# A change to a kernel

A Trainium2 kernel in raw Bass. Each change is traced through the code before it is run; then its result is given, and at the end why.

## The inputs

From the reference program:

~~~python
kernel_name = 'mk_xattn_seq_d4_seqx_r8_47b00c'
~~~

The reference program's inputs, by name, type and shape:

~~~text
x: float32 [16, 56, 256]
ctx_1024: float32 [16, 1500, 128]
pos_1xS: int32 [1, 56]
mask_BxS2_bk0: bool [16, 1500]
mask_BxS_ik0: int32 [16, 56]
L0_xattn_W_mem: float32 [256, 128]
L0_xattn_W_gate: float32 [256, 512]
L0_xattn_b_gate: float32 [256]
L0_xattn_norm_w: float32 [256]
L1_xattn_ln_q_g: float32 [256]
L1_xattn_ln_q_b: float32 [256]
L1_xattn_Wq: float32 [256, 1024]
L1_xattn_Wkv: float32 [128, 2048]
L1_xattn_Wo: float32 [1024, 256]
L1_xattn_attn_gate: float32 [1]
L1_xattn_ln_ff_g: float32 [256]
L1_xattn_ln_ff_b: float32 [256]
L1_xattn_W1: float32 [256, 1024]
L1_xattn_W2: float32 [1024, 256]
L1_xattn_ff_gate: float32 [1]
L2_xattn_ln_in_w: float32 [256]
L2_xattn_ln_post_attn_w: float32 [256]
L2_xattn_ln_post_cross_w: float32 [256]
L2_xattn_v_qkv: float32 [256, 768]
L2_xattn_l_qkv: float32 [256, 768]
L2_xattn_v_dense: float32 [256, 256]
L2_xattn_l_dense: float32 [256, 256]
L2_xattn_cq_w: float32 [256, 128]
L2_xattn_ckv_w: float32 [128, 256]
L2_xattn_cdense_w: float32 [128, 256]
L2_xattn_v_gate: float32 [256, 688]
L2_xattn_v_up: float32 [256, 688]
L2_xattn_v_down: float32 [688, 256]
L2_xattn_l_gate: float32 [256, 688]
L2_xattn_l_up: float32 [256, 688]
L2_xattn_l_down: float32 [688, 256]
L3_xattn_ln_q_g: float32 [256]
L3_xattn_ln_q_b: float32 [256]
L3_xattn_Wq: float32 [256, 1024]
L3_xattn_Wkv: float32 [128, 2048]
L3_xattn_Wo: float32 [1024, 256]
L3_xattn_attn_gate: float32 [1]
L3_xattn_ln_ff_g: float32 [256]
L3_xattn_ln_ff_b: float32 [256]
L3_xattn_W1: float32 [256, 1024]
L3_xattn_W2: float32 [1024, 256]
L3_xattn_ff_gate: float32 [1]
~~~

## The kernel

This version passes the check below. Parts that the changes do not touch are left out, as marked.

~~~python
import numpy as np
import concourse.bass as bass
from concourse import mybir
from concourse.alu_op_type import AluOpType as ALU
from contextlib import ExitStack
F32 = mybir.dt.float32
F32R = mybir.dt.float32r
BF16 = mybir.dt.bfloat16
U8 = mybir.dt.uint8
I32 = mybir.dt.int32
ACT = mybir.ActivationFunctionType
AX = mybir.AxisListType
B, S, D, C, KEYS = 16, 56, 256, 128, 1500
PAD = 64
NT = B * PAD // 128
HEADS = 16
HQ = HEADS * S
RT = HQ // 128
KP, KT = 125, 12
CH = 3
CHK = KEYS // CH
DH = 64
INNER = HEADS * DH
FF = 4 * D
HD2, CHD = 16, 8
II = 688
IT = [(i, min(128, II - i)) for i in range(0, II, 128)]
VECTORS = [f"L{l}_{n}" for l in (1, 3) for n in ("ln_q_g", "ln_q_b", "ln_ff_g", "ln_ff_b")] + [
    "L2_ln_in_w", "L2_ln_post_attn_w", "L2_ln_post_cross_w"]
BIG = 3.3895313892515355e38
HALF = B // 2
class Tally:
    def __init__(self, handle):
        self.handle, self.count = handle, 0
class Point:
    def __init__(self, tally, value, loop=None):
        self.tally, self.value, self.loop = tally, value, loop
class Loop:
    def __init__(self, trips, tallies):
        self.trips, self.at_start, self.per = trips, {s: s.count for s in tallies}, {}
    def close(self):
        for s, c in self.at_start.items():
            self.per[s] = s.count - c
            s.count += (self.trips - 1) * self.per[s]
class Queue:
    def __init__(self, tally, step):
        self.step = step
        self.items, self.stack, self.tally, self.held, self.loop = [], [], tally, [], None
        self.last = None
    def do(self, fn, *waits, tally=None, by=1, quiet=False, apart=False):
        waits = self.held + list(waits)
        self.held = []
        s = None if quiet else (tally or self.tally)
        if s:
            s.count += by
        self.items.append((fn, [w for w in waits if w], s, by, apart))
        p = Point(s, s.count, self.loop) if s else None
        if p:
            self.last = p
        return p
    def wait(self, *points):
        self.held += list(points)
def emit(eng, items, step):
    def write(items, it, loop):
        waited = {}
        for item in items:
            if isinstance(item[0], Loop):
# ... lines 68 to 70 left out
                continue
            fn, waits, s, by, apart = item
            need, on_register = {}, False
            for w in waits:
# ... lines 75 to 82 left out
            for (sig, per), value in need.items():
                if waited.get((sig, per), -1) >= value:
                    continue
                waited[(sig, per)] = value
                eng.wait_ge(sig.handle, it * per + value if per else value)
                on_register = on_register or (per and loop is not None)
            if on_register and apart:
# ... lines 90 to 96 left out
class Program:
    def __init__(self, nc, ctx):
        self.nc, self.ctx, self.tallies = nc, ctx, []
        self.pe, self.act, self.dve, self.pool, self.sp = (
            Queue(self.tally(n), self.tally(n + "_step")) for n in ("s_pe", "s_act", "s_dve", "s_pool", "s_sp"))
        self.queues = [self.pe, self.act, self.dve, self.pool, self.sp]
        self.psum = [ctx.enter_context(nc.psum_tensor(f"bank{i}", [128, 512], F32)) for i in range(8)]
        self.bank_free = [None] * 8
        self.next_bank = 0
    def tally(self, name):
        s = Tally(self.ctx.enter_context(self.nc.semaphore(name)))
        self.tallies.append(s)
        return s
    def sbuf(self, name, width, dt=F32, scope=None):
        return (scope or self.ctx).enter_context(self.nc.sbuf_tensor(name, [128, width], dt))[:, :]
    def join(self, *more):
        last = [q.last for q in self.queues[:4]]
        for q in self.queues[:4]:
            q.wait(*last, *more)
        return last
    def bank(self):
        i = self.next_bank
        self.next_bank = (i + 1) % 8
        return i, self.psum[i], self.bank_free[i]
    def open_loop(self, trips):
        loop = Loop(trips, self.tallies)
        for q in self.queues:
            q.stack.append(q.items)
            q.items, q.loop = [], loop
        return loop
    def close_loop(self, loop):
        loop.close()
        for q in self.queues:
            body, q.items = q.items, q.stack.pop()
            q.items.append((loop, body))
            q.loop = None
def view(ap, dims, **sizes):
    return ap.rearrange(dims, **sizes)
def build(nc, io, out):
    ctx = ExitStack()
    with ctx:
        p = Program(nc, ctx)
        pe, act, dve, pool, sp = p.queues
        X = p.sbuf("x_nat", NT * D).rearrange("p (t d) -> p t d", t=NT)
        QO_flat = p.sbuf("q_and_o", B * HQ)
        QO = QO_flat.rearrange("p (b r) -> p b r", b=B)
        kt_raw = p.sbuf("ctx_T", KEYS)
        kn_raw = p.sbuf("ctx_nat", KT * C)
        mask_raw = p.sbuf("mask_bytes", KEYS, U8)
        value_w = p.sbuf("value_weights", INNER)
        ident = p.sbuf("ident", 128)
        vecs = p.sbuf("vectors", 2 * len(VECTORS))
        gates = p.sbuf("gates", 4)
        mv = p.sbuf("stats", NT * 6).rearrange("p (t s) -> p t s", t=NT)
        mean_var = p.sbuf("mean_var", NT * 2).rearrange("p (t s) -> p t s", t=NT)
        st = p.sbuf("row_stats", 8 * NT).rearrange("p (a t) -> p a t", t=NT)
        expert = p.sbuf("expert", 2 * NT).rearrange("p (a t) -> p a t", t=NT)
        rope = p.sbuf("rope", 2 * HD2)
        causal = p.sbuf("causal", S)
        head8 = p.sbuf("head8", HEADS)
        head16 = p.sbuf("head16", 8)
        mx = p.sbuf("row_max", 2 * 8).rearrange("p (a c) -> p a c", a=2)
        self_st = p.sbuf("self_stats", 3 * 16).rearrange("p (k c) -> p k c", k=3)
        dense = ExitStack()
        XT = p.sbuf("x_T", 4 * B * PAD, scope=dense).rearrange("p (k n) -> p k n", k=4)
        A = p.sbuf("area", 12 * B * PAD, scope=dense)
        W = p.sbuf("weights", 10240, scope=dense)
        small = p.sbuf("small", 640, scope=dense)
        dense.close()
        l0_p_T = [A[:, i * 3072:(i + 1) * 3072].rearrange("p (k c) -> p k c", k=KT) for i in range(2)]
        l0_scores = [A[:, 6144 + i * KEYS:6144 + (i + 1) * KEYS] for i in range(2)]
        l0_zeros = A[:, 9144:9144 + KEYS]
        att = ExitStack()
        def parts(name, width):
            return [[p.sbuf(f"{name}_{part}{i}", width, F32R, scope=att) for i in range(2)]
                    for part in ("high", "low")]
        KTs, KNs, QSs = parts("keys_T", KEYS), parts("keys_nat", KT * C), parts("q_stage", 256)
        PTs = [[x.rearrange("p (k c) -> p k c", k=KT) for x in both] for both in parts("p_T", KT * 256)]
        SB = [p.sbuf(f"scores{i}", KEYS, scope=att) for i in range(2)]
        MB = [p.sbuf(f"mask{i}", KEYS, BF16, scope=att) for i in range(2)]
        att.close()
        s_const = p.tally("s_const")
        s_w = {n: p.tally(f"s_w_{n}") for n in ("l0", "l0b", "l1a", "l1b", "l2a", "l2b", "l3a", "l3b")}
        s_out = p.tally("s_out")
        def load(dst, src, sig, *waits):
            return sp.do(lambda e, it: e.dma_start(dst, src), *waits, tally=sig, by=16)
        def vec(name, k):
            c = 2 * VECTORS.index(name) + k
            return vecs[:, c:c + 1]
        L0W = W[:, 8192:10240]
        w_mem = L0W[:, 0:2 * C].rearrange("p (k c) -> p k c", k=2)
        w_memT = L0W[:, 256:512]
        w_gateT = L0W[:, 512:1536].rearrange("p (k n) -> p k n", k=4)
        b_gate = L0W[:, 1536:1792]
        norm_w = L0W[:, 1792:2048]
        x0T = XT[:, 0:2, :].rearrange("p k (b q) -> p k b q", b=B)
        load(w_mem, io["W_mem"].rearrange("(k p) c -> p k c", p=128), s_w["l0"])
        load(XT[:, 0:2, :], io["xT"], s_w["l0"])
        load(ident, io["ident"], s_w["l0"])
        def gated_names(l):
            return {n: f"L{l}_{n}" for n in ("ln_q_g", "ln_q_b", "ln_ff_g", "ln_ff_b")}
        ctx_rows = io["ctx"].rearrange("b (p k) c -> b p (k c)", p=KP)
        def memory_attention(tag, per_trip, units, groups, q_src, dest, kt_buf, kn_buf, copy_q, peel):
            nb, U, G = per_trip, len(units), len(groups)
            sp.wait(*[q.last for q in p.queues[:4]])
            trips = B // nb
            kt_sig = [p.tally(f"s_{tag}_kt{i}") for i in range(nb)]
            kn_sig = [p.tally(f"s_{tag}_kn{i}") for i in range(nb)]
            s_q = p.tally(f"s_{tag}_q")
            s_sc = p.tally(f"s_{tag}_scores")
            s_mx = p.tally(f"s_{tag}_max")
            s_ex = p.tally(f"s_{tag}_exp")
            s_nm = p.tally(f"s_{tag}_norm")
            s_rc = p.tally(f"s_{tag}_recip")
            s_nx = p.tally(f"s_{tag}_negmax")
            s_tr = p.tally(f"s_{tag}_transposed")
            s_ea = p.tally(f"s_{tag}_evac_act")
            s_ed = p.tally(f"s_{tag}_evac_dve")
            s_pv = p.tally(f"s_{tag}_sums")
            s_ov = p.tally(f"s_{tag}_o_out")
            group_of, col_of = {}, {}
            for g, (us, _, _) in enumerate(groups):
                for n, u in enumerate(us):
                    group_of[u], col_of[u] = g, 128 * n
            last_unit = {b: max(u for u in range(U) for x in units[u] if x[2] == b) for b in range(nb)}
            first_unit = {b: min(u for u in range(U) for x in units[u] if x[2] == b) for b in range(nb)}
            last_group = {b: max(g for g in range(G) for x in groups[g][2] if x[0] == b)
                          for b in range(nb)}
            rows_free = {b: groups[last_group[b]][1][-1] - U for b in range(nb)}
            def trip(depth, drain, carried, loop, index):
                now, missed, first = {}, set(), depth == 0
                def at(name, i):
                    if (name, i) in now:
                        return now[(name, i)]
                    if (name, i) in carried:
                        c = carried[(name, i)]
                        return Point(c.tally, c.value, loop) if loop else c
                    missed.add((name, i))
                    return None
                def loads(b):
                    def batch(it):
                        return index(it) * nb + b
                    scores_done = at("scores", last_unit[b] - U)
                    now[("kt", b)] = sp.do(
                        lambda e, it: e.dma_start(
                            kt_buf(b), io["ctxT"][bass.ds(batch(it), 1)].rearrange("o c k -> (o c) k")),
                        scores_done, tally=kt_sig[b], by=16, apart=True)
                def load_rows(b):
                    def batch(it):
                        return index(it) * nb + b
                    sums_done = at("sums", last_group[b] - G)
                    for lo, hi in ((0, 112), (112, KP)):
                        now[("kn", b)] = sp.do(
                            lambda e, it, lo=lo, hi=hi: e.dma_start(
                                kn_buf(b)[lo:hi, :],
                                ctx_rows[bass.ds(batch(it), 1), lo:hi, :]
                                .rearrange("o p n -> (o p) n")),
                            sums_done, tally=kn_sig[b], by=16, apart=True)
                def stage(b):
                    now[("q", b)] = pool.do(
                        lambda e, it: copy_q(e, b, index(it)),
                        at("scores", last_unit[b] - U), tally=s_q)
                def scores(u):
                    for c in range(CH):
                        for n, (row, m, b, q0) in enumerate(units[u]):
                            now[("scores", u)] = now[("scores%d" % c, u)] = pe.do(
                                lambda e, it, c=c, row=row, m=m, b=b, q0=q0: e.matmul(
                                    p.psum[c][row:row + m, 0:CHK], q_src(b)[:, q0:q0 + m],
                                    kt_buf(b)[:, c * CHK:(c + 1) * CHK], start=True, stop=True),
                                at("kt", b), at("q", b), at("max%d" % c, u - 1),
                                tally=s_sc)
                def maxima(u):
                    for c in range(CH):
                        now[("max", u)] = now[("max%d" % c, u)] = dve.do(
                            lambda e, it, c=c: e.tensor_tensor_reduce(
                                out=l0_scores[u % 2][:, c * CHK:(c + 1) * CHK], in0=p.psum[c][:, 0:CHK],
                                in1=l0_zeros[:, c * CHK:(c + 1) * CHK], scale=1.0, scalar=-BIG,
                                op0=ALU.add, op1=ALU.max, accum_out=mx[:, u % 2, c:c + 1]),
                            at("scores%d" % c, u),
                            at("transposed", u - 2), at("exp", u - 2), tally=s_mx, apart=True)
                    now[("negmax", u)] = dve.do(
                        lambda e, it: e.tensor_reduce(mx[:, u % 2, 3:4], mx[:, u % 2, 0:3], AX.X,
                                                      ALU.max, negate=True),
                        now[("max", u)], tally=s_nx)
                def exponentials(u):
                    now[("exp", u)] = act.do(
                        lambda e, it: e.activation(l0_scores[u % 2], l0_scores[u % 2], ACT.Exp,
                                                   bias=mx[:, u % 2, 3:4],
                                                   accum_out=mx[:, u % 2, 4:5]),
                        at("negmax", u), tally=s_ex)
                def normalise(u):
                    now[("recip", u)] = dve.do(
                        lambda e, it: e.reciprocal(mx[:, u % 2, 5:6], mx[:, u % 2, 4:5]),
                        at("exp", u), tally=s_rc)
                    now[("norm", u)] = dve.do(
                        lambda e, it: e.tensor_scalar(l0_scores[u % 2], l0_scores[u % 2], mx[:, u % 2, 5:6], None,
                                                      ALU.mult),
                        now[("recip", u)], tally=s_nm)
                def transposes(u):
                    for c in range(CH):
                        for k in range(4):
                            x = pe.do(
                                lambda e, it, c=c, k=k: e.transpose(
                                    p.psum[3 + c][0:KP, 128 * k:128 * k + 128],
                                    l0_scores[u % 2][:, (4 * c + k) * KP:(4 * c + k + 1) * KP], ident),
                                at("norm", u), at("evac%d" % c, u - 1),
                                tally=s_tr, quiet=(k < 3))
                        now[("transposed", u)] = now[("transposed%d" % c, u)] = x
                def evacuate(u, c):
                    g = group_of[u % U]
                    gi = g if u >= 0 else g - G
                    dst = l0_p_T[g % 2][0:KP, 4 * c:4 * c + 4, col_of[u % U]:col_of[u % U] + 128]
                    src = p.psum[3 + c][0:KP, :].rearrange("p (k r) -> p k r", k=4)
                    if c < 2:
                        fn, q, s = (lambda e, it: e.copy(dst, src)), act, s_ea
                    else:
                        fn, q, s = (lambda e, it: e.tensor_copy(dst, src)), dve, s_ed
                    now[("evac%d" % c, u)] = q.do(fn, at("transposed%d" % c, u), at("sums", gi - 2),
                                                  tally=s)
                def sums(g, part, parts):
                    us, _, work = groups[g % G]
                    todo = [(k, w) for w in work for k in range(KT)]
                    n = len(todo)
                    for i in range(n * part // parts, n * (part + 1) // parts):
                        k, (b, c0, width, o0) = todo[i]
                        bi, ui = b + (g // G) * nb, us[-1] + (g // G) * U
                        x = pe.do(
                            lambda e, it, k=k, b=b, c0=c0, width=width, o0=o0: e.matmul(
                                p.psum[6 + g % 2][:, o0:o0 + width], kn_buf(b)[0:KP, k * C:(k + 1) * C],
                                l0_p_T[g % 2][0:KP, k, c0:c0 + width], start=(k == 0), stop=(k == KT - 1)),
                            at("kn", bi), at("evac0", ui), at("evac1", ui), at("evac2", ui),
                            at("o_out", g - 2), tally=s_pv, quiet=(i < n - 1))
                    if part == parts - 1:
                        now[("sums", g)] = x
                def o_out(g):
                    work = groups[g % G][2]
                    width = max(o0 + w for _, _, w, o0 in work)
                    back = -(g // G)
                    now[("o_out", g)] = dve.do(
                        lambda e, it: e.tensor_copy(dest(g % G, index(it) - back),
                                                    p.psum[6 + g % 2][:, 0:width]),
                        at("sums", g), tally=s_ov)
                def in_slot(s):
                    for g, (_, slots, _) in enumerate(groups):
                        for n, x in enumerate(slots):
                            for back in range(min(depth, 2) + 1):
                                if x == s + back * U:
                                    yield g - back * G, n, len(slots)
                def out_in_slot(s):
                    for g, (_, slots, _) in enumerate(groups):
                        for back in range(min(depth, 2) + 1):
                            if slots[-1] + 1 == s + back * U:
                                yield g - back * G
                slots_here = max(x[1][-1] for x in groups) + 2 - U if drain else U
                if not drain:
                    for b in range(nb):
                        loads(b)
                        if first or rows_free[b] < 0:
                            load_rows(b)
                for s in range(slots_here):
                    if not drain:
                        for b in range(nb):
                            if first_unit[b] == s:
                                stage(b)
                        scores(s)
                        maxima(s)
                        exponentials(s)
                    for g, part, parts in in_slot(s):
                        if g < 0 or not drain:
                            sums(g, part, parts)
                    for b in range(nb):
                        if not (first or drain) and rows_free[b] == s:
                            load_rows(b)
                    for g in out_in_slot(s):
                        if g < 0 or not drain:
                            o_out(g)
                    if not drain:
                        normalise(s)
                    if (s == 0 and not first) or (s > 0 and not drain):
                        transposes(s - 1)
                        for c in range(CH):
                            evacuate(s - 1, c)
                return now, missed
            def shifted(now):
                size = {"q": nb, "kt": nb, "kn": nb, "sums": G, "o_out": G}
                return {(n, i - size.get(n, U)): v for (n, i), v in now.items()}
            carried = {}
            for j in range(peel):
                before = carried
                now, _ = trip(j, False, carried, None, lambda it, j=j: j)
                carried = {**{(n, i - {"q": nb, "kt": nb, "kn": nb, "sums": G,
                                       "o_out": G}.get(n, U)): v for (n, i), v in before.items()},
                           **shifted(now)}
            loop = p.open_loop(trips - peel)
            now, missed = trip(peel, False, carried, loop, lambda it: it + peel)
            p.close_loop(loop)
            after = shifted(now)
            for key, point in after.items():
                assert key not in missed, key
                if key in carried:
                    assert point.value == carried[key].value + loop.per[point.tally], key
            trip(trips, True, after, None, lambda it: trips)
            p.join()
        raw_free = {"kt": None, "kn": None, "mask": None}
        GROUPS = [[2 * g + n for n in range(2) if 2 * g + n < RT] for g in range((RT + 1) // 2)]
        NG = len(GROUPS)
        def cross_attention(tag, masked):
            nb, U, G, trips = 2, 2 * RT, 2 * NG, B // 2
            s_ktl, s_knl, s_ml = (p.tally(f"s_{tag}_{n}_loaded") for n in ("keysT", "keys", "mask"))
            s_kt, s_kn, s_mb, s_q = (p.tally(f"s_{tag}_{n}") for n in ("keysT", "keys", "mask", "q"))
            s_sc, s_mx, s_nx = (p.tally(f"s_{tag}_{n}") for n in ("scores", "max", "negmax"))
            s_ex, s_rc, s_nm = (p.tally(f"s_{tag}_{n}") for n in ("exp", "recip", "norm"))
            s_tr, s_eh, s_el = (p.tally(f"s_{tag}_{n}") for n in ("transposed", "high", "low"))
            s_pv, s_ov = (p.tally(f"s_{tag}_{n}") for n in ("sums", "o_out"))
            size = {"scores": U, "max": U, "negmax": U, "exp": U, "recip": U, "norm": U,
                    "transposed": U, "high": U, "low": U, "sums": G, "o_out": G, "q": G}
            slots_of = [[3 + u for u in us] for us in GROUPS]
            kn_slots = range(3, 3 + CH)
            def shifted(now):
                return {(n, i - size.get(n.rstrip("012"), nb)): v for (n, i), v in now.items()}
            def trip(carried, loop, index, kind):
                now, missed = {}, set()
                def at(name, i):
                    if (name, i) in now:
                        return now[(name, i)]
                    if (name, i) in carried:
                        c = carried[(name, i)]
                        return Point(c.tally, c.value, loop) if loop else c
                    missed.add((name, i))
                    return None
                def batch(it, v):
                    return bass.ds(index(it) * nb + v, 1)
                def load_kt(v):
                    now[("kt_raw", v)] = sp.do(
                        lambda e, it: e.dma_start(
                            kt_raw, io["ctxT"][batch(it, v)].rearrange("o c k -> (o c) k")),
                        at("kt2", v - 1), raw_free["kt"] if kind == "start" else None,
                        tally=s_ktl, by=16, apart=True)
                def load_kn(v):
                    for lo, hi in ((0, 112), (112, KP)):
                        now[("kn_raw", v)] = sp.do(
                            lambda e, it, lo=lo, hi=hi: e.dma_start(
                                kn_raw[lo:hi, :],
                                ctx_rows[batch(it, v), lo:hi, :].rearrange("o p n -> (o p) n")),
                            at("kn2", v - 1), raw_free["kn"] if kind == "start" else None,
                            tally=s_knl, by=16, apart=True)
                def load_mask(v):
                    if masked:
                        now[("mask_raw", v)] = sp.do(
                            lambda e, it: e.dma_start(
                                mask_raw, io["mask"][batch(it, v), :].to_broadcast([128, KEYS])),
                            at("mask", v - 1), raw_free["mask"] if kind == "start" else None,
                            tally=s_ml, by=16, apart=True)
                def cut(high, low, src, sig, *waits, moving=False):
                    if moving:
                        h = pool.do(lambda e, it: e.tensor_copy(high, src(it)), *waits, tally=sig)
                    else:
                        h = pool.do(lambda e, it: e.tensor_scalar(high, src(it), 1.0, 1.0,
                                                                  ALU.mult, ALU.mult),
                                    *waits, tally=sig, apart=True)
                    return pool.do(lambda e, it: e.tensor_tensor(
                        low, src(it), high.bitcast(F32), ALU.subtract), h, tally=sig, apart=True)
                def cut_kt(v, c):
                    cols = slice(c * CHK, (c + 1) * CHK)
                    now[("kt%d" % c, v)] = cut(
                        KTs[0][v % 2][:, cols], KTs[1][v % 2][:, cols], lambda it: kt_raw[:, cols], s_kt,
                        at("kt_raw", v), at("scores", (v - 1) * RT - 1))
                def cut_kn(v, c):
                    cols = slice(4 * c * C, 4 * (c + 1) * C)
                    now[("kn%d" % c, v)] = cut(
                        KNs[0][v % 2][0:KP, cols], KNs[1][v % 2][0:KP, cols],
                        lambda it: kn_raw[0:KP, cols], s_kn,
                        at("kn_raw", v), at("sums", (v - 1) * NG - 1))
                def cut_q(g):
                    v, us = g // NG, GROUPS[g % NG]
                    lo, n = 128 * us[0], 128 * len(us)
                    now[("q", g)] = cut(
                        QSs[0][g % 2][:, 0:n], QSs[1][g % 2][:, 0:n],
                        lambda it: QO[:, batch(it, v), lo:lo + n].rearrange("p o r -> p (o r)"), s_q,
                        at("scores", (g - 2) // NG * RT + GROUPS[(g - 2) % NG][-1]), moving=True)
                def bias(v):
                    if masked:
                        now[("mask", v)] = pool.do(
                            lambda e, it: e.tensor_scalar(MB[v % 2], mask_raw, -1.0, BIG,
                                                          ALU.add, ALU.mult),
                            at("mask_raw", v), at("max", (v - 1) * RT - 1), tally=s_mb, apart=True)
                def scores(u):
                    g, b = u // RT * NG + (u % RT) // 2, u // RT
                    lo = 128 * ((u % RT) % 2)
                    for c in range(CH):
                        cols = slice(c * CHK, (c + 1) * CHK)
                        for n, (i, j) in enumerate(((0, 0), (0, 1), (1, 0))):
                            x = pe.do(lambda e, it, c=c, i=i, j=j, n=n, cols=cols: e.matmul(
                                p.psum[c][:, 0:CHK], QSs[i][g % 2][:, lo:lo + 128], KTs[j][b][:, cols],
                                start=(n == 0), stop=(n == 2)),
                                at("kt%d" % c, b), at("q", g), at("max%d" % c, u - 1),
                                tally=s_sc, quiet=(n < 2))
                        now[("scores", u)] = now[("scores%d" % c, u)] = x
                def maxima(u):
                    b = u // RT
                    mb = MB[b] if masked else MB[0]
                    for c in range(CH):
                        now[("max", u)] = now[("max%d" % c, u)] = dve.do(
                            lambda e, it, c=c: e.tensor_tensor_reduce(
                                out=SB[u % 2][:, c * CHK:(c + 1) * CHK], in0=p.psum[c][:, 0:CHK],
                                in1=mb[:, c * CHK:(c + 1) * CHK], scale=1.0, scalar=-BIG,
                                op0=ALU.add, op1=ALU.max, accum_out=mx[:, u % 2, c:c + 1]),
                            at("scores%d" % c, u), at("mask", b if masked else 0),
                            at("transposed", u - 2), at("exp", u - 2), tally=s_mx, apart=True)
                    now[("negmax", u)] = dve.do(
                        lambda e, it: e.tensor_reduce(mx[:, u % 2, 3:4], mx[:, u % 2, 0:3], AX.X,
                                                      ALU.max, negate=True),
                        now[("max", u)], tally=s_nx)
                def exponentials(u):
                    now[("exp", u)] = act.do(
                        lambda e, it: e.activation(SB[u % 2], SB[u % 2], ACT.Exp,
                                                   bias=mx[:, u % 2, 3:4],
                                                   accum_out=mx[:, u % 2, 4:5]),
                        at("negmax", u), tally=s_ex)
                def normalise(u):
                    now[("recip", u)] = dve.do(
                        lambda e, it: e.reciprocal(mx[:, u % 2, 5:6], mx[:, u % 2, 4:5]),
                        at("exp", u), at("norm", u - 2), tally=s_rc)
                    now[("norm", u)] = act.do(
                        lambda e, it: e.activation(SB[u % 2], SB[u % 2], ACT.Copy,
                                                   scale=mx[:, u % 2, 5:6]),
                        now[("recip", u)], tally=s_nm)
                def transposes(u):
                    for c in range(CH):
                        for k in range(4):
                            x = pe.do(
                                lambda e, it, c=c, k=k: e.transpose(
                                    p.psum[3 + c][0:KP, 128 * k:128 * k + 128],
                                    SB[u % 2][:, (4 * c + k) * KP:(4 * c + k + 1) * KP], ident),
                                at("norm", u), at("low%d" % c, u - 1),
                                tally=s_tr, quiet=(k < 3))
                        now[("transposed", u)] = now[("transposed%d" % c, u)] = x
                def evacuate(u, c):
                    g = u // RT * NG + (u % RT) // 2
                    lo = 128 * ((u % RT) % 2)
                    high, low = (PTs[i][g % 2][0:KP, 4 * c:4 * c + 4, lo:lo + 128] for i in range(2))
                    src = p.psum[3 + c][0:KP, :].rearrange("p (k r) -> p k r", k=4)
                    h = act.do(lambda e, it: e.copy(high, src),
                               at("transposed%d" % c, u), at("sums", g - 2), tally=s_eh)
                    now[("low%d" % c, u)] = now[("low", u)] = dve.do(
                        lambda e, it: e.tensor_tensor(low, src, high.bitcast(F32), ALU.subtract),
                        h, tally=s_el)
                def sums(g, part, of):
                    us = GROUPS[g % NG]
                    b, width = g // NG, 128 * len(us)
                    last_u = b * RT + us[-1]
                    for k in range(KT * part // of, KT * (part + 1) // of):
                        cols = slice(k * C, (k + 1) * C)
                        for n, (i, j) in enumerate(((0, 0), (0, 1), (1, 0))):
                            stop = k == KT - 1 and n == 2
                            x = pe.do(
                                lambda e, it, k=k, i=i, j=j, n=n, cols=cols, stop=stop: e.matmul(
                                    p.psum[6 + g % 2][:, 0:width], KNs[i][b % 2][0:KP, cols],
                                    PTs[j][g % 2][0:KP, k, 0:width], start=(k == 0 and n == 0),
                                    stop=stop),
                                at("kn%d" % (k // 4), b), at("low", last_u), at("o_out", g - 2),
                                tally=s_pv, quiet=not stop)
                    if part == of - 1:
                        now[("sums", g)] = x
                def o_out(g):
                    us = GROUPS[g % NG]
                    lo, n = 128 * us[0], 128 * len(us)
                    now[("o_out", g)] = dve.do(
                        lambda e, it: e.tensor_copy(
                            QO[:, batch(it, g // NG), lo:lo + n].rearrange("p o r -> p (o r)"),
                            p.psum[6 + g % 2][:, 0:n]),
                        at("sums", g), tally=s_ov)
                if kind == "start":
                    load_kt(0), load_kn(0), load_mask(0)
                    if not masked:
                        now[("mask", 0)] = now[("mask", -nb)] = pool.do(
                            lambda e, it: e.memset(MB[0], 0.0), tally=s_mb)
                    cut_kt(0, 0), cut_q(0), bias(0), cut_kt(0, 1), cut_kt(0, 2)
                    load_kt(1), load_mask(1)
                    for c in range(CH):
                        cut_kn(0, c)
                    load_kn(1)
                    return now, missed
                first, last, drain = kind == "first", kind == "last", kind == "drain"
                work = {}
                for g in range(0 if first else -NG, 0 if drain else G):
                    ss = [g // NG * RT + x for x in slots_of[g % NG]]
                    for n, x in enumerate(ss):
                        if 0 <= x < (3 if drain else U):
                            work.setdefault(x, []).append((g, n, len(ss)))
                for s in range(3 if drain else U):
                    b, j = s // RT, s % RT
                    ahead = not drain and not (last and b == nb - 1)
                    ahead2 = not drain and not last
                    if not drain:
                        scores(s)
                        maxima(s)
                        exponentials(s)
                    for g, n, of in work.get(s, []):
                        sums(g, n, of)
                        if n == of - 1:
                            o_out(g)
                    if not drain:
                        if j % 2 == 0 and (ahead or j // 2 < NG - 1):
                            cut_q(b * NG + j // 2 + 1)
                        if j < CH and ahead:
                            cut_kt(b + 1, j)
                        if j in kn_slots and ahead:
                            cut_kn(b + 1, j - 3)
                        if j == RT - 1 and ahead:
                            bias(b + 1)
                        if ahead2 and j == CH - 1:
                            load_kt(b + 2)
                        if ahead2 and j == kn_slots[-1]:
                            load_kn(b + 2)
                        if ahead2 and j == RT - 1:
                            load_mask(b + 2)
                        normalise(s)
                    if (s > 0 and not drain) or (s == 0 and not first):
                        transposes(s - 1)
                        for c in range(CH):
                            evacuate(s - 1, c)
                return now, missed
            def whole(index, kind, carried):
                now, _ = trip(carried, None, index, kind)
                return {**shifted(carried), **shifted(now)}
            carried, _ = trip({}, None, lambda it: 0, "start")
            carried = whole(lambda it: 0, "first", carried)
            loop = p.open_loop(trips - 2)
            now, missed = trip(carried, loop, lambda it: it + 1, "more")
            p.close_loop(loop)
            after = shifted(now)
            for key, point in after.items():
                assert key not in missed, key
                if key in carried:
                    assert point.value == carried[key].value + loop.per[point.tally], key
            if not masked:
                after[("mask", 0)] = carried[("mask", -nb)]
            after = whole(lambda it: trips - 1, "last", after)
            raw_free["kt"], raw_free["kn"] = after[("kt2", -1)], after[("kn2", -1)]
            if masked:
                raw_free["mask"] = after[("mask", -1)]
            trip(after, None, lambda it: trips, "drain")
            p.join()
        turn = [0]
        def either(*engines):
            turn[0] += 1
            return (act, dve)[turn[0] % 2]
        def scale_out(dst, src, scale, *waits, q=None):
            q = q or either()
            if q is act:
                return act.do(lambda e, it: e.activation(dst, src, ACT.Copy, scale=scale), *waits)
            return dve.do(lambda e, it: e.tensor_scalar(dst, src, scale, None, ALU.mult), *waits)
        def product(steps, width, *waits, rows=128, row0=0, shape=None):
            i, bank, free = p.bank()
            for n, (lhsT, rhs) in enumerate(steps):
                o = bank[row0:row0 + rows, 0:width]
                x = pe.do(lambda e, it, lhsT=lhsT, rhs=rhs, o=o, n=n: e.matmul(
                    o, lhsT, rhs, start=(n == 0), stop=(n == len(steps) - 1)),
                    free, *waits, quiet=(n < len(steps) - 1))
            return i, bank, x
        def tokens(arr, k, half):
            return arr[:, k, :].rearrange("p (b q) -> p b q", b=B)[:, HALF * half:HALF * half + HALF, 0:S]
        def real(ap):
            return ap.rearrange("p (b q) -> p b q", q=S)
        def rstd(src, eps, scale, *waits):
            a = dve.do(lambda e, it: e.tensor_scalar(st[:, 0, :], src, scale, eps, ALU.mult, ALU.add),
                       *waits)
            r = act.do(lambda e, it: e.activation(st[:, 1, :], st[:, 0, :], ACT.Sqrt), a)
            return dve.do(lambda e, it: e.reciprocal(st[:, 2, :], st[:, 1, :]), r)
        XN = A[:, 8192:12288].rearrange("p (k t d) -> p k t d", k=2, t=NT)
        def transposed_norm(kind, g, bias, masked, *waits):
            if kind == "layer":
# ... lines 670 to 673 left out
                r = rstd(mean_var[:, :, 1], 1e-5, 1.0, done)
            else:
                for t in range(NT):
                    done = dve.do(lambda e, it, t=t: e.tensor_tensor_reduce(
                        out=XN[:, 1, t, :], in0=X[:, t, :], in1=X[:, t, :], scale=1.0, scalar=0.0,
                        op0=ALU.mult, op1=ALU.add, accum_out=st[:, 3, t:t + 1]), *waits)
                r = rstd(st[:, 3, :], 1e-6, 1.0 / D, done)
            if masked:
                for m in range(2):
                    r2 = dve.do(lambda e, it, m=m: e.tensor_tensor(
                        st[:, 4 + m, :], st[:, 2, :], expert[:, m, :], ALU.mult), r)
            n_k = 4 if masked else 2
            for m in range(2 if masked else 1):
# ... lines 687 to 721 left out
        def pads(arr, k):
            return pool.do(lambda e, it: e.memset(
                arr.rearrange("p (x q) -> p x q", q=PAD)[:, 0:k * B, S:PAD], 0.0))
# ... lines 725 to 738 left out
        QS = W[:, 4096:4096 + 4 * PAD]
        def stage_q0(e, b, j):
            return e.tensor_copy(QS[:, b * PAD:(b + 1) * PAD],
                                 q0T[:, bass.ds(j * 4 + b, 1), :].rearrange("p o q -> p (o q)"))
        def dest0(g, j):
            return mcT.rearrange("p (t r) -> p t r", t=NT)[:, bass.ds(j * 2 + g, 1), :] \
                .rearrange("p o r -> p (o r)")
# ... lines 746 to 756 left out
        load(gates, io["gates"].to_broadcast([128, 4]), s_const)
        def w3(lo, k, n):
            return W[:, lo:lo + k * n].rearrange("p (k n) -> p k n", k=k)
        g_wq, g_wkT = w3(0, 2, INNER), w3(2048, 8, C)
        g_wo, g_w1, g_w2 = w3(4096, 8, D), w3(6144, 2, FF), w3(8192, 8, D)
        def load_gated_a(l, *waits):
            load(g_wq, io[f"L{l}_Wq"].rearrange("(k p) n -> p k n", p=128), s_w[f"l{l}a"], *waits)
            load(g_wkT, io[f"L{l}_WkT"].rearrange("(k p) n -> p k n", p=128), s_w[f"l{l}a"])
            load(value_w, io[f"L{l}_Wkv"][:, INNER:2 * INNER], s_w[f"l{l}a"])
        def load_gated_b(l, *waits):
            b = s_w[f"l{l}b"]
            load(g_wo, io[f"L{l}_Wo"].rearrange("(k p) n -> p k n", p=128), b, *waits)
            load(g_w1, io[f"L{l}_W1"].rearrange("(k p) n -> p k n", p=128), b)
            load(g_w2, io[f"L{l}_W2"].rearrange("(k p) n -> p k n", p=128), b)
# ... lines 771 to 806 left out
        def residual(t, bank, x, gate):
            if gate is None:
                return dve.do(lambda e, it: e.tensor_tensor(X[:, t, :], bank[:, 0:D], X[:, t, :],
                                                            ALU.add), x)
            return dve.do(lambda e, it: e.scalar_tensor_tensor(
                X[:, t, :], bank[:, 0:D], gates[:, gate:gate + 1], X[:, t, :], ALU.mult, ALU.add), x)
        def head_queries(q_dst, half, h):
            return QO[:, HALF * half:HALF * half + HALF, S * h:S * h + S]
# ... lines 815 to 908 left out
        i, bank, x = product([(onehot[0:S, :], table[0:S, :])], 2 * HD2, b2)
# ... lines 910 to 913 left out
        QKT = QO_flat[:, 0:4096].rearrange("p (k n) -> p k n", k=4)
        V = QO_flat[:, 4096:6144].rearrange("p (t d) -> p t d", t=NT)
        QB = QO_flat[:, 6144:8192].rearrange("p (b k h q) -> p b k h q", b=2, k=2, h=8)
        SS = QO_flat[:, 8192:9216].rearrange("p (j b q) -> p j b q", j=8, b=2)
        ST = QO_flat[:, 9216:10240].rearrange("p (j r) -> p j r", j=8)
        VS = QO_flat[:, 10240:10496]
# ... lines 920 to 925 left out
        before = [pe.last, dve.last, pool.last]
# ... lines 927 to 958 left out
        CN = A[:, 4096:6144].rearrange("p (t d) -> p t d", t=NT)
# ... lines 960 to 1031 left out
        WM = A[:, 1024:3072].rearrange("p (h c) -> p h c", h=HEADS)
# ... lines 1033 to 1057 left out
        CV = A[:, 0:HEADS * C].rearrange("p (h c) -> p h c", h=HEADS)
# ... lines 1059 to 1075 left out
        HT = A.rearrange("p (x n) -> p x n", x=12)
# ... lines 1077 to 1100 left out
        sp.do(None, done, quiet=True)
# ... lines 1102 to 1104 left out
                def run(eng, q=q):
                    emit(eng, q.items, q.step)
                {"sync": block.sync, "gpsimd": block.gpsimd, "scalar": block.scalar,
                 "tensor": block.tensor, "vector": block.vector}[name](run)
def natural(a):
    z = np.zeros((B, PAD) + a.shape[2:], a.dtype)
    z[:, :S] = a
    return np.ascontiguousarray(z.reshape(NT, 128, *a.shape[2:]).swapaxes(0, 1))
def kernel(**inputs):
# ... lines 1114 to 1158 left out
    io = {n: nc.dram_tensor(f"in_{n}", v.shape, mybir.dt.from_np(v.dtype), kind="ExternalInput").ap()
          for n, v in a.items()}
    out = nc.dram_tensor("out", (2, S, NT, D), F32, kind="ExternalOutput").ap()
# ... lines 1162 to 1166 left out
~~~

## The check

Each version is built for the chip and then run in the instruction-level simulator with its race detector on. The run must end, and the outputs must be finite and agree with the reference within bounds. A version can fail by a data race, a semaphore race, a deadlock, NaN or inf, wrong values, a read of memory that it has not written, or a refusal by the build. The simulator fills memory that was never written with NaN and refuses most reads of bytes that still belong to an earlier tile.

## Change 1, to the kernel above

~~~diff
--- before.py
+++ after.py
@@ -174,6 +174,9 @@
         PTs = [[x.rearrange("p (k c) -> p k c", k=KT) for x in both] for both in parts("p_T", KT * 256)]
         SB = [p.sbuf(f"scores{i}", KEYS, scope=att) for i in range(2)]
         MB = [p.sbuf(f"mask{i}", KEYS, BF16, scope=att) for i in range(2)]
+        diagonal = [p.sbuf(f"diagonal{i}", 128, scope=att) for i in range(2)]
+        inverse = [p.sbuf(f"inverse{i}", 256, scope=att) for i in range(2)]
+        ones = p.sbuf("ones", 128, scope=att)
         att.close()
         s_const = p.tally("s_const")
         s_w = {n: p.tally(f"s_w_{n}") for n in ("l0", "l0b", "l1a", "l1b", "l2a", "l2b", "l3a", "l3b")}
@@ -405,10 +408,11 @@
             s_ktl, s_knl, s_ml = (p.tally(f"s_{tag}_{n}_loaded") for n in ("keysT", "keys", "mask"))
             s_kt, s_kn, s_mb, s_q = (p.tally(f"s_{tag}_{n}") for n in ("keysT", "keys", "mask", "q"))
             s_sc, s_mx, s_nx = (p.tally(f"s_{tag}_{n}") for n in ("scores", "max", "negmax"))
-            s_ex, s_rc, s_nm = (p.tally(f"s_{tag}_{n}") for n in ("exp", "recip", "norm"))
+            s_ex, s_rc, s_dg = (p.tally(f"s_{tag}_{n}") for n in ("exp", "recip", "diagonal"))
             s_tr, s_eh, s_el = (p.tally(f"s_{tag}_{n}") for n in ("transposed", "high", "low"))
             s_pv, s_ov = (p.tally(f"s_{tag}_{n}") for n in ("sums", "o_out"))
-            size = {"scores": U, "max": U, "negmax": U, "exp": U, "recip": U, "norm": U,
+            s_sp, s_in = (p.tally(f"s_{tag}_{n}") for n in ("spread", "inverse"))
+            size = {"scores": U, "max": U, "negmax": U, "exp": U, "recip": U, "diagonal": U, "spread": U, "inverse": U,
                     "transposed": U, "high": U, "low": U, "sums": G, "o_out": G, "q": G}
             slots_of = [[3 + u for u in us] for us in GROUPS]
             kn_slots = range(3, 3 + CH)
@@ -513,14 +517,25 @@
                                                    bias=mx[:, u % 2, 3:4],
                                                    accum_out=mx[:, u % 2, 4:5]),
                         at("negmax", u), tally=s_ex)
-                def normalise(u):
+                def reciprocals(u):
                     now[("recip", u)] = dve.do(
                         lambda e, it: e.reciprocal(mx[:, u % 2, 5:6], mx[:, u % 2, 4:5]),
-                        at("exp", u), at("norm", u - 2), tally=s_rc)
-                    now[("norm", u)] = act.do(
-                        lambda e, it: e.activation(SB[u % 2], SB[u % 2], ACT.Copy,
+                        at("exp", u), at("diagonal", u - 2), tally=s_rc)
+                    now[("diagonal", u)] = act.do(
+                        lambda e, it: e.activation(diagonal[u % 2], ident, ACT.Copy,
                                                    scale=mx[:, u % 2, 5:6]),
-                        now[("recip", u)], tally=s_nm)
+                        now[("recip", u)], at("spread", u - 2), tally=s_dg)
+                def spread(u):
+                    g = u // RT * NG + (u % RT) // 2
+                    lo = 256 + 128 * ((u % RT) % 2)
+                    now[("spread", u)] = pe.do(
+                        lambda e, it: e.matmul(p.psum[6 + g % 2][:, lo:lo + 128], ones,
+                                               diagonal[u % 2], start=True, stop=True),
+                        at("diagonal", u), at("o_out", g - 2), tally=s_sp)
+                    now[("inverse", u)] = act.do(
+                        lambda e, it: e.copy(inverse[g % 2][:, lo - 256:lo - 128],
+                                             p.psum[6 + g % 2][:, lo:lo + 128]),
+                        now[("spread", u)], tally=s_in)
                 def transposes(u):
                     for c in range(CH):
                         for k in range(4):
@@ -528,7 +543,7 @@
                                 lambda e, it, c=c, k=k: e.transpose(
                                     p.psum[3 + c][0:KP, 128 * k:128 * k + 128],
                                     SB[u % 2][:, (4 * c + k) * KP:(4 * c + k + 1) * KP], ident),
-                                at("norm", u), at("low%d" % c, u - 1),
+                                at("exp", u), at("low%d" % c, u - 1),
                                 tally=s_tr, quiet=(k < 3))
                         now[("transposed", u)] = now[("transposed%d" % c, u)] = x
                 def evacuate(u, c):
@@ -562,12 +577,13 @@
                     us = GROUPS[g % NG]
                     lo, n = 128 * us[0], 128 * len(us)
                     now[("o_out", g)] = dve.do(
-                        lambda e, it: e.tensor_copy(
+                        lambda e, it: e.tensor_tensor(
                             QO[:, batch(it, g // NG), lo:lo + n].rearrange("p o r -> p (o r)"),
-                            p.psum[6 + g % 2][:, 0:n]),
-                        at("sums", g), tally=s_ov)
+                            p.psum[6 + g % 2][:, 0:n], inverse[g % 2][:, 0:n], ALU.mult),
+                        at("sums", g), at("inverse", g // NG * RT + us[-1]), tally=s_ov, apart=True)
                 if kind == "start":
                     load_kt(0), load_kn(0), load_mask(0)
+                    now[("ones", 0)] = pool.do(lambda e, it: e.memset(ones, 1.0), tally=s_q)
                     if not masked:
                         now[("mask", 0)] = now[("mask", -nb)] = pool.do(
                             lambda e, it: e.memset(MB[0], 0.0), tally=s_mb)
@@ -591,7 +607,16 @@
                     if not drain:
                         scores(s)
                         maxima(s)
+                    if (s > 0 and not drain) or (s == 0 and not first):
+                        transposes(s - 1)
+                        for c in range(CH):
+                            evacuate(s - 1, c)
+                    if not drain:
                         exponentials(s)
+                    if (s > 0 and not drain) or (s == 0 and not first):
+                        reciprocals(s - 1)
+                    if (s > 1 and not drain) or (s < 2 and not first):
+                        spread(s - 2)
                     for g, n, of in work.get(s, []):
                         sums(g, n, of)
                         if n == of - 1:
@@ -611,11 +636,6 @@
                             load_kn(b + 2)
                         if ahead2 and j == RT - 1:
                             load_mask(b + 2)
-                        normalise(s)
-                    if (s > 0 and not drain) or (s == 0 and not first):
-                        transposes(s - 1)
-                        for c in range(CH):
-                            evacuate(s - 1, c)
                 return now, missed
             def whole(index, kind, carried):
                 now, _ = trip(carried, None, index, kind)
~~~

### Trace

1. Hunks in order.
 - SBUF in the `att` scope gains `diagonal` (2 x 128 fp32), `inverse` (2 x 256) and `ones` (128).
 - Tally `s_nm` becomes `s_dg`. `s_sp` and `s_in` are new, and `size` gains "diagonal", "spread" and "inverse" at U.
 - `normalise` becomes `reciprocals`: DVE writes `mx` column 5, ACT writes `diagonal[u % 2]`.
 - `spread`: PE writes `p.psum[6 + g % 2]` columns 256..511, ACT copies them to `inverse[g % 2]`.
 - `transposes` waits on "exp" instead of "norm".
 - `o_out` multiplies by `inverse`. The start trip memsets `ones` on `s_q`.
 - Slot order becomes scores, maxima, transposes, evacuate, exponentials, reciprocals(s-1), spread(s-2), sums.

2. Space. The persistent buffers add up thus: `X` 8192, `QO` 57344, `kt_raw` 6000, `kn_raw` 6144, mask 1500, `value_w` 4096, `ident` 512, the rest 1384, giving 85172 bytes. The old `att` scope: keys_T 24000, keys_nat 24576, q_stage 4096, p_T 49152, scores 12000, masks 6000, giving 119824. With 1024 + 2048 + 512 = 3584 added, the total is 208580. The Trainium skill on SBUF gives about 208 KiB usable, which is 212992 bytes. About 4.3 KiB is left; padding of the few odd sizes costs far less. It fits.

3. Arithmetic. Is the inverse laid out correctly? `ones`.T @ diag(r) gives out[m, n] = r[n], so each column n holds the reciprocal of query row n. Sums have output columns by query row and C on partitions, so the product normalises column by column. Unnormalised exponentials are at most 1. For u=1 `lo` is 384, and `inverse[:, 128:256]` is written, matching `o_out`'s 0:256. For group 3 (u=6) only 256:384 is used, with n=128. Values agree. DVE takes one PSUM input and one SBUF input, which is legal.

4. Who writes `ones` before PE reads it? The pool memset raises `s_q` to 1, and `cut_q(0)` follows on the same queue and tally, ending at 3. `scores(0)` waits for that point, and PE reaches `spread(0)` later. The pool instructions before it in that count are included, so the read is covered.

5. Lifetimes in `mx` after the norm wait was dropped.
 - Column 4: `exp(u)` overwrites what `recip(u-2)` reads. ACT ran `diagonal(u-2)` in slot u-1 after waiting for `recip(u-2)`, so ACT has already seen it.
 - Column 5: `recip(u)` waits for `diagonal(u-2)`.
 - `diagonal[u % 2]`: its write waits for `spread(u-2)`.
 - `SB`: `maxima(u)` waits for `transposed(u-2)` and `exp(u-2)`, and no norm remains to touch it.
 - `inverse[g % 2]`: `spread` waits for `o_out(g-2)`, and the copy waits for `spread`.
 All these close.

6. Trip indices, with RT=7, U=14, NG=4, G=8. In the loop at s=0, `spread(-2)` gives g = -4+2 = -2, bank 6, lo 384. At s=1, `spread(-1)` gives g=-1, bank 7, lo 256. Their waits on `o_out(-4)` and `o_out(-3)` come from the preceding trip. The first trip emits 12 spreads and each loop trip 14, so "spread" 11 moves from 12 to 26, equal to `per`; the assertion holds. The drain emits `reciprocals(-1)` at s=0 and spreads at s=0 and 1; `o_out(-1)` at s=2 finds its inverse.

7. Deadlock? `spread(4)` in slot 6 needs `o_out(0)` from slot 4. `spread(7)` in slot 9 needs `o_out(2)` from slot 8. `spread(9)` in slot 11 needs `o_out(3)` from slot 9. Every wait points backwards in issue order, and no cycle appears.

8. Does `start=True` in `spread` break an open accumulation? The Trainium skill on PSUM says the flag clears the written bits of the whole bank over the quadrants. Group 0 has sums in slots 3 and 4, while its spreads are in slots 2 and 3, the latter emitted before `sums`. Group 2 spreads in 6 and 7 and sums in 7 and 8. Group 6 spreads in 13 and 14 (slot 0 of the next trip) and sums from 14 on, spread first. No spread lands between two sums of the same bank. The first sum clears bits only, leaving the spread data. This closes.

9. Bank sharing between engines. The copy in `spread` is an ACT read of bank 6 + g % 2, and `sums` writes columns 0:width of that same bank. What keeps them apart? For g=0, slot 3:
 - PE order: scores(3), transposes(2), spread(1), then 18 matmuls of `sums(0, 0, 2)` into bank 6.
 - ACT order: the three high copies of u=2, exp(3), diagonal(2), then inverse(1), which reads bank 6 columns 384:512.
 - The waits of sums are `at("kn%d" % (k // 4), b), at("low", last_u), at("o_out", g - 2)`. `low(1)` is DVE work of slot 2, emitted before inverse(1) and independent of it. `o_out(-2)` is absent. None names "inverse".
 PE may therefore write bank 6 from the moment spread(1) ends, while ACT still has an exponential over 1500 columns and a diagonal ahead of its read. The 18 matmuls of 256 columns run across that time.

10. A second pair: inverse(0) is an ACT read of bank 6 in slot 2, and spread(1) is a PE write of bank 6 in slot 3. Spread(1) waits for diagonal(1), which sits before inverse(0) in the ACT queue. Scores(3) waits for DVE maxima, and transposes(2) for exp(2), also earlier on ACT, and for `low(1)`. Nothing names inverse(0) here either.

11. Do disjoint columns save it? The Trainium skill on PSUM says a TensorE write with a ScalarE read in the same bank and quadrant collides even at disjoint columns, raises an error and spoils the read. Both accesses cover all 128 partitions, hence every quadrant. The other shared banks stay ordered: 0..2 by "max", 3..5 by "low". `o_out` does wait for the last sum and for its group's last inverse, so only the ACT copy is exposed.

12. Weighing. Space, indices, values, accumulation bits and buffer reuse all close. What remains is the ACT copy of the spread columns, unordered against `sums` of the same group in banks 6 and 7, every group, with overlap likely given the queue positions. Byte ranges are disjoint, so the fault is met only if the detector works by bank; the check lists bank conflicts among data races. The forecast is a data race, first seen around inverse(0) or inverse(1) in bank 6.

Verdict before the run: it fails with a data race (chance of passing: 30 in 100).

### Result

The version failed with a data race.

~~~text
PsumBankConflict: PSUM bank conflict (core 0): PE WRITE(bank6) and the earlier Activation READ(bank6) both use PSUM bank 6, partitions 0-31, and nothing orders them: the earlier instruction is Activation instruction #80 and engine PE is only synchronized with Activation instructions through #79.
Prior Instruction I-2106 : ACT TensorCopy wait:S[s_l1_spread]>=1 out=[dt.float32@inverse0_set:[[256, 128], [1, 128]]] in=[dt.float32@bank6_set+256:[[512, 128], [1, 128]]]  update:S[s_l1_inverse]++1
Current Instruction I-5145 :  PE Matmult wait:S[s_l1_diagonal]>=2 out=[dt.float32@bank6_set+384:[[512, 128], [1, 128]]] in=[dt.float32@diagonal1_set:[[128, 128], [1, 128]], dt.float32@ones_set:[[128, 128], [1, 128]]] start_tensor_calc=True stop_tensor_calc=True tile_size=(128, 128) tile_position=(0, 0)  update:S[s_l1_spread]++1
~~~

## Trying a fix

Step 10 found this pair: I-2106, Activation #80, is inverse(0); I-5145 is spread(1), synchronized only through #79, diagonal(1). Step 9's sums need the same order. The moved evacuate(7) and evacuate(0) also lost their waits: sums(2) and sums(-2) finish later in that slot.

~~~diff
--- before.py
+++ after.py
@@ -532,5 +532,5 @@
                         lambda e, it: e.matmul(p.psum[6 + g % 2][:, lo:lo + 128], ones,
                                                diagonal[u % 2], start=True, stop=True),
-                        at("diagonal", u), at("o_out", g - 2), tally=s_sp)
+                        at("diagonal", u), at("o_out", g - 2), at("inverse", u - 1), tally=s_sp)
                     now[("inverse", u)] = act.do(
                         lambda e, it: e.copy(inverse[g % 2][:, lo - 256:lo - 128],
@@ -571,4 +571,5 @@
                                     stop=stop),
                                 at("kn%d" % (k // 4), b), at("low", last_u), at("o_out", g - 2),
+                                at("inverse", last_u),
                                 tally=s_pv, quiet=not stop)
                     if part == of - 1:
@@ -610,6 +611,4 @@
                     if (s > 0 and not drain) or (s == 0 and not first):
                         transposes(s - 1)
-                        for c in range(CH):
-                            evacuate(s - 1, c)
                     if not drain:
                         exponentials(s)
@@ -622,4 +621,7 @@
                         if n == of - 1:
                             o_out(g)
+                    if (s > 0 and not drain) or (s == 0 and not first):
+                        for c in range(CH):
+                            evacuate(s - 1, c)
                     if not drain:
                         if j % 2 == 0 and (ahead or j // 2 < NG - 1):
~~~

Spread and sums now wait for the ACT reads of their bank. Evacuation follows sums, so sums(2) and sums(-2) are recorded before p_T is reused. Every new wait names work already issued; inverse(-3) is carried, moving from count 12 to 26, and the drain has inverse(-2) and inverse(-1). No space is added. The remaining risk is another hidden ordering fault or a left-out wait limit; passing is likely. Chance of passing: 86 in 100.

The patched version passed the check.

The pass confirms both waits on `inverse` and the moved evacuation together; no hunk ran alone, and nothing ran on a chip. The p_T reuse is read from the code, since no run reported it. The patch cures both faults. It gives up the change's placing of `evacuate` ahead of `sums`, and the sums' overlap with the ACT copies to `inverse`. For spread(7) the wait on inverse(6) is needless: that copy reads the other bank.

## Why change 1 failed

For the bank, the message and step 11 give the deciding rule: accesses by two engines are kept apart by bank and quadrant, whatever the columns. Before the change, `cross_attention` had no ACT reader of banks 6 and 7, and `o_out(g - 2)` ordered the DVE read against the next sums.

The second fault comes through the helper `at`, which returns a point already recorded in this trip or carried into it, and otherwise `None`, so no wait. In slot 8 the moved `evacuate(7)` asked for `sums` 2 before that slot recorded it. Its copies could then overwrite `p_T` rows that the second half of those sums, k 6 to 11, had yet to read. Before the change `evacuate` stood after `sums` in the slot.

By the rule of step 11 a chip is harmed wherever the two bank accesses overlap: `PSUM_COLLISION` and wrong data in the read. How often they overlap was not run.

The trace in hindsight. Step 10 decided it, with the bank rule of step 11. One clause of step 12 is false: the check does not list bank conflicts among data races; it names a data race and a semaphore race, and the result showed that a bank conflict counts as a data race. Step 12 is also wrong that buffer reuse closes: step 5 leaves out `p_T`, whose wait the new slot order of step 1 drops for `evacuate(7)`, and in later trips for `evacuate(0)`.

Step 12 weighs the `sums` pair more heavily, yet names inverse(0) as a first place; the message settles that the spread pair comes first. The `sums` pair of step 9 follows from the code but was not reported, and neither was the `p_T` reuse. The patched version orders both. The result settles that for this PE write and Activation read in PSUM the detector goes by bank, not bytes, and that the build accepted the space of step 2.

To carry over. When a change parks a second product in spare columns of an accumulation bank and another engine copies it out, check that every later matmul into the same bank and quadrants, the sibling product included, is ordered after the copy, by a wait on it or on work that follows it; a wait on the instruction queued just before the copy is not enough. When it also moves a call earlier, check that each point the call waits on has been recorded by then.
